# A change to a kernel

A Trainium2 kernel in raw Bass. Each change is traced through the code before it is run; then its result is given, and at the end why.

## The inputs

From the reference program:

~~~python
kernel_name = 'mk_dlrm_tower_d1_rec_r8_325c94'
~~~

The reference program's inputs, by name, type and shape:

~~~text
dense_ctx: float32 [2048, 16]
ids: int32 [2048, 40]
tbl_0: float32 [12500, 64]
tbl_1: float32 [1250, 64]
tbl_2: float32 [1250, 64]
tbl_3: float32 [125000, 64]
tbl_4: float32 [1250, 64]
tbl_5: float32 [12500, 64]
tbl_6: float32 [125000, 64]
tbl_7: float32 [1000, 64]
tbl_8: float32 [1000, 64]
tbl_9: float32 [125000, 64]
tbl_10: float32 [12500, 64]
tbl_11: float32 [1250, 64]
tbl_12: float32 [12500, 64]
tbl_13: float32 [1250, 64]
tbl_14: float32 [1000, 64]
tbl_15: float32 [1250, 64]
tbl_16: float32 [1250, 64]
tbl_17: float32 [1250, 64]
tbl_18: float32 [1250, 64]
tbl_19: float32 [1250, 64]
tbl_20: float32 [1000, 64]
tbl_21: float32 [1000, 64]
tbl_22: float32 [1250, 64]
tbl_23: float32 [1000, 64]
tbl_24: float32 [1250, 64]
tbl_25: float32 [12500, 64]
tbl_26: float32 [12500, 64]
tbl_27: float32 [1250, 64]
tbl_28: float32 [1250, 64]
tbl_29: float32 [12500, 64]
tbl_30: float32 [1250, 64]
tbl_31: float32 [1000, 64]
tbl_32: float32 [1000, 64]
tbl_33: float32 [1000, 64]
tbl_34: float32 [1000, 64]
tbl_35: float32 [1250, 64]
tbl_36: float32 [1250, 64]
tbl_37: float32 [1000, 64]
tbl_38: float32 [1000, 64]
tbl_39: float32 [1250, 64]
W_top1: float32 [796, 512]
b_top1: float32 [512]
W_top2: float32 [512, 256]
b_top2: float32 [256]
W_top3: float32 [256, 1]
L0_rec_W: float32 [780, 64, 64]
~~~

## The kernel

This version passes the check below.

~~~python
import concourse.bass as bass
import concourse.mybir as mybir
import numpy as np
from contextlib import ExitStack
B, F, D, DENSE = 2048, 40, 64, 16
N1, N2 = 512, 256
P128 = 128
GROUPS = 4
GB = B // GROUPS
TILES = GB // P128
PAIRS = F // 2
def unit_list():
    out = []
    for k in reversed(range(PAIRS)):
        out += [(k, jp) for jp in range(PAIRS - 1, k, -1)]
        if k % 2 == 0:
            out.append((k, k))
    return out
UNITS = unit_list()
NU = len(UNITS)
QUADS = NU // 2
ZT = 7
FIRST_QUADS = QUADS - 16 * (ZT - 1)
DENSE_ROW = 16
W_COLS = 2 * D
W_UNITS, W_SLOTS = 10, 3
W_LOADS = NU // W_UNITS
START = {}
for _n, (_k, _jp) in enumerate(UNITS):
    START.setdefault(_k, _n)
START[PAIRS - 1] = 0
def z_tile(q):
    return (0, q) if q < FIRST_QUADS else (1 + (q - FIRST_QUADS) // 16, (q - FIRST_QUADS) % 16)
def tile_end(t):
    return FIRST_QUADS + 16 * t
def z_place(block, half):
    tile, at = z_tile(block // 4)
    return 32 * (block % 4) + 2 * at + half, tile
def unit_pairs(n):
    k, jp = UNITS[n]
    if k == jp:
        return [(0, 1, 2 * k, 2 * k + 1, False), (1, 0, 2 * k + 2, 2 * k + 3, True)]
    return [(b, h, 2 * k + b, 2 * jp + h, False) for b in range(2) for h in range(2)]
def z_slot(g, t):
    return ZT if t == 0 and g % 2 else t
U_SLOTS, P_SLOTS, STAGE_SLOTS = 3, 12, 5
BATCH, LAG = 8, 4
MLP_STEPS = N1 // P128 + N2 // P128 + 1
TOTAL = GROUPS * NU
RAMP_UNITS, UNITS_PER_PAIR, PAIR_LEAD = 112, 10, 18
def boundary(n):
    return n + (BATCH - 1 - n) % BATCH + 0.5
def tr_at(m):
    if m < PAIRS:
        first = START[PAIRS - 1 - m]
        return first - 0.5 + 0.01 * m if m < 9 else min(first - 4.5, 6.4 * m - 16)
    return boundary(RAMP_UNITS + UNITS_PER_PAIR * (m - PAIRS) + PAIR_LEAD) + 0.0001 * (m % PAIRS)
def gather_after(m, i):
    if m < PAIRS:
        return 0
    return RAMP_UNITS + UNITS_PER_PAIR * (m - PAIRS) + i * UNITS_PER_PAIR // (2 * TILES)
def red_at(q):
    last = 2 * q + 1
    return min(boundary(last + LAG), TOTAL - 0.4) + 0.01 + 0.00001 * q
def mlp_at(g, m):
    at = red_at((g + 1) * QUADS - 1)
    return at + 0.01 * (m + 1) if g == GROUPS - 1 else int(at) + (m + (m >= 4) + (m == 6)) * BATCH + 0.6
def pe_order():
    steps = [(tr_at(m), ("tr", *divmod(m, PAIRS))) for m in range(GROUPS * PAIRS)]
    steps += [(n, ("main", *divmod(n, NU))) for n in range(TOTAL)]
    steps += [(red_at(q), ("red", *divmod(q, QUADS))) for q in range(GROUPS * QUADS)]
    steps += [(mlp_at(g, m), ("mlp", g, m)) for g in range(GROUPS) for m in range(MLP_STEPS)]
    return [s for _, s in sorted(steps, key=lambda x: x[0])]
PE_STEPS = pe_order()
T_USES = [s for s in PE_STEPS if s[0] in ("tr", "mlp") and s[:2] != ("mlp", GROUPS - 1)]
T_AT = {s: k for k, s in enumerate(T_USES)}
def act_order():
    steps = [(tr_at(m) + 0.000001, ("v", *divmod(m, PAIRS))) for m in range(GROUPS * PAIRS)]
    steps += [(red_at(g * QUADS + tile_end(t) - 1) + 0.000001, ("z", g, t)) for g in range(GROUPS) for t in range(ZT)]
    steps += [(mlp_at(g, m) + 0.000001, ("mlp", g, m)) for g in range(GROUPS) for m in range(MLP_STEPS)]
    return [s for _, s in sorted(steps, key=lambda x: x[0])]
def build(nc, ids, tables, dense_t, w_units, w1, b1, w2, b2, w3, y):
    fp32, i32 = mybir.dt.float32, mybir.dt.int32
    ALU = mybir.AluOpType
    ACT = mybir.ActivationFunctionType
    ctx = ExitStack()
    with ctx:
        def sb(name, shape, dt=fp32):
            return ctx.enter_context(nc.sbuf_tensor(name, shape, dt))
        def sem(name):
            return ctx.enter_context(nc.semaphore(name))
        V = sb("V", [P128, 2, PAIRS, GB])
        wf = sb("wf", [P128, W_SLOTS, W_UNITS * W_COLS])
        P = sb("P", [P128, P_SLOTS, 2, GB])
        z = sb("z", [P128, ZT + 1, GB])
        w1s = sb("w1s", [P128, ZT, N1])
        w2s = sb("w2s", [P128, N1 // P128, N2])
        w3s = sb("w3s", [P128, N2 // P128])
        b1s = sb("b1s", [P128, N1 // P128])
        b2s = sb("b2s", [P128, N2 // P128])
        h1 = sb("h1", [P128, N1 // P128, GB])
        h2 = sb("h2", [P128, N2 // P128, GB])
        ys = sb("ys", [P128, GB])
        stage = sb("stage", [P128, STAGE_SLOTS, TILES, P128])
        idx = sb("idx", [P128, GROUPS * TILES, F], i32)
        ident = sb("ident", [P128, P128])
        sel = sb("sel", [P128, 62])
        Ups = ctx.enter_context(nc.psum_tensor("Ups", [P128, U_SLOTS, 2, GB], fp32))
        Tps = ctx.enter_context(nc.psum_tensor("Tps", [P128, GB], fp32))
        Zps = ctx.enter_context(nc.psum_tensor("Zps", [P128, GB], fp32))
        idx_loaded = sem("idx_loaded")
        consts_loaded = sem("consts_loaded")
        ident_zeroed = sem("ident_zeroed")
        ident_ready = sem("ident_ready")
        sel_zeroed = sem("sel_zeroed")
        sel_ready = sem("sel_ready")
        gathered = [sem(f"gathered{n}") for n in range(STAGE_SLOTS)]
        wf_loaded = [sem(f"wf_loaded{n}") for n in range(W_SLOTS)]
        dense_loaded = sem("dense_loaded")
        tr_done = sem("tr_done")
        main_done = sem("main_done")
        red_done = sem("red_done")
        mlp_done = sem("mlp_done")
        mul_done = sem("mul_done")
        v_done = sem("v_done")
        z_done = sem("z_done")
        mlp_out = sem("mlp_out")
        y_written = sem("y_written")
        block = ctx.enter_context(nc.Block())
        def mlp_bank(g, x):
            return Ups[:, x // 2, x % 2, :] if g == GROUPS - 1 and x < 6 else Tps[:, :]
        def wait(eng, s, value):
            if value > 0:
                eng.wait_ge(s, value)
        @block.sync
        def _(sp):
            sp.dma_start(idx[:, :, :], ids).then_inc(idx_loaded, 16)
            for c in range(GROUPS * W_LOADS):
                if c == W_SLOTS:
                    for dst, src in (
                        (w1s[:, :, :], w1),
                        (w2s[:, :, :], w2.rearrange("(k p) n -> p k n", p=P128)),
                        (w3s[:, :], w3),
                        (b1s[:, :], b1),
                        (b2s[:, :], b2),
                    ):
                        sp.dma_start(dst, src).then_inc(consts_loaded, 16)
                wait(sp, main_done, (c - W_SLOTS + 1) * W_UNITS)
                x = c % W_LOADS
                sp.dma_start(wf[:, c % W_SLOTS, :], w_units[:, x * W_UNITS * W_COLS:(x + 1) * W_UNITS * W_COLS]
                             ).then_inc(wf_loaded[c % W_SLOTS], 16)
            sp.wait_ge(y_written, 16 * GROUPS)
        @block.gpsimd
        def _(pool):
            pool.memset(ident[:, :], 0.0).then_inc(ident_zeroed, 1)
            pool.wait_ge(ident_zeroed, 1)
            pool.affine_select(out=ident[:, :], in_=ident[:, :], compare_op=ALU.not_equal, fill=1.0, base=0,
                               pattern=[[-1, P128]], channel_multiplier=1).then_inc(ident_ready, 1)
            pool.wait_ge(idx_loaded, 16)
            for m in range(GROUPS * PAIRS):
                g, r = divmod(m, PAIRS)
                wait(pool, tr_done, m - STAGE_SLOTS + 1)
                for t in range(TILES):
                    for f in range(2):
                        wait(pool, mul_done, gather_after(m, 2 * t + f))
                        field = 2 * (PAIRS - 1 - r) + f
                        pool.indirect_dma_start(
                            out=stage[:, m % STAGE_SLOTS, t, D * f:D * f + D], out_offset=None, in_=tables[field][:, :],
                            in_offset=bass.IndirectOffsetOnAxis(ap=idx[:, g * TILES + t, field:field + 1], axis=0),
                        ).then_inc(gathered[m % STAGE_SLOTS], 16)
        @block.scalar
        def _(act):
            for kind, g, x in act_order():
                if kind == "v":
                    m = g * PAIRS + x
                    act.wait_ge(tr_done, m + 1)
                    wait(act, mul_done, (g - 1) * NU)
                    act.copy(V[:, g % 2, PAIRS - 1 - x, :], Tps[:, :]).then_inc(v_done, 1)
                elif kind == "z":
                    act.wait_ge(red_done, g * QUADS + tile_end(x))
                    if g and x:
                        act.wait_ge(mlp_done, (g - 1) * MLP_STEPS + 4)
                    if g > 1 and not x:
                        act.wait_ge(mlp_done, (g - 2) * MLP_STEPS + 4)
                    act.copy(z[:, z_slot(g, x), :], Zps[:, :]).then_inc(z_done, 1)
                    if x == 0:
                        act.wait_ge(z_done, g * ZT + 1)
                        act.dma_start(z[DENSE_ROW:DENSE_ROW + DENSE, z_slot(g, 0), :],
                                      dense_t[:, g * GB:(g + 1) * GB]).then_inc(dense_loaded, 16)
                else:
                    out = mlp_bank(g, x)
                    if g == 0 and x == 0:
                        act.wait_ge(consts_loaded, 16 * 5)
                    act.wait_ge(mlp_done, g * MLP_STEPS + x + 1)
                    if x < 4:
                        act.activation(h1[:, x, :], out, ACT.Relu, bias=b1s[:, x:x + 1]
                                       ).then_inc(mlp_out, 1)
                    elif x < 6:
                        act.activation(h2[:, x - 4, :], out, ACT.Relu, bias=b2s[:, x - 4:x - 3]
                                       ).then_inc(mlp_out, 1)
                    else:
                        wait(act, y_written, 16 * g)
                        act.copy(ys[0:1, :], out[0:1, :]).then_inc(mlp_out, 1)
                        act.wait_ge(mlp_out, (g + 1) * MLP_STEPS)
                        act.dma_start(y[g * GB:(g + 1) * GB, :].rearrange("n o -> o n"), ys[0:1, :]
                                      ).then_inc(y_written, 16)
        @block.vector
        def _(dve):
            dve.memset(sel[:, :], 0.0).then_inc(sel_zeroed, 1)
            dve.wait_ge(sel_zeroed, 1)
            dve.memset(sel[0:D, 30:31], 1.0).then_inc(sel_ready, 1)
            dve.memset(sel[D:P128, 31:32], 1.0).then_inc(sel_ready, 1)
            for n in range(TOTAL):
                g, x = divmod(n, NU)
                k, jp = UNITS[x]
                slot = n % U_SLOTS
                if k == jp:
                    v = V[:, g % 2, k:k + 2, :]
                else:
                    v = V[:, g % 2, jp:jp + 1, :].to_broadcast([P128, 2, GB])
                dve.wait_ge(main_done, n + 1)
                wait(dve, red_done, (n - P_SLOTS) // 2 + 1)
                dve.tensor_tensor(P[:, n % P_SLOTS, :, :], Ups[:, slot, :, :], v, ALU.mult).then_inc(mul_done, 1)
        @block.tensor
        def _(pe):
            pe.wait_ge(ident_ready, 1)
            pe.wait_ge(sel_ready, 2)
            def wait_bank(step):
                if T_AT[step] == 0:
                    return
                kind, g, x = T_USES[T_AT[step] - 1]
                if kind == "tr":
                    pe.wait_ge(v_done, g * PAIRS + x + 1)
                else:
                    pe.wait_ge(mlp_out, g * MLP_STEPS + x + 1)
            for step in PE_STEPS:
                kind, g, x = step
                if step in T_AT:
                    wait_bank(step)
                if kind == "tr":
                    m = g * PAIRS + x
                    pe.wait_ge(gathered[m % STAGE_SLOTS], 16 * 2 * TILES * (m // STAGE_SLOTS + 1))
                    for t in range(TILES):
                        last = pe.transpose(Tps[:, P128 * t:P128 * (t + 1)], stage[:, m % STAGE_SLOTS, t, :],
                                            ident[:, :])
                    last.then_inc(tr_done, 1)
                elif kind == "main":
                    n = g * NU + x
                    k, jp = UNITS[x]
                    c, u = divmod(n, W_UNITS)
                    wait(pe, mul_done, n - U_SLOTS + 1)
                    if u == 0:
                        pe.wait_ge(wf_loaded[c % W_SLOTS], 16 * (c // W_SLOTS + 1))
                    pe.wait_ge(v_done, g * PAIRS + PAIRS - k)
                    for b in range(2):
                        rows = slice(D * b, D * b + D)
                        pair = k + 1 if b and k == jp else k
                        last = pe.matmul(Ups[:, n % U_SLOTS, b, :], wf[rows, c % W_SLOTS, u * W_COLS:(u + 1) * W_COLS],
                                         V[rows, g % 2, pair, :], start=True, stop=True)
                    last.then_inc(main_done, 1)
                elif kind == "red":
                    tile, q = z_tile(x)
                    pe.wait_ge(mul_done, g * NU + 2 * x + 2)
                    if q == 0:
                        wait(pe, z_done, g * ZT + tile)
                    for strip in range(4):
                        n = g * NU + 2 * x + strip // 2
                        last = pe.matmul(Zps[32 * strip:32 * strip + 32, :],
                                         sel[:, 30 - 2 * q:62 - 2 * q], P[:, n % P_SLOTS, strip % 2, :],
                                         start=q == 0, stop=x + 1 == tile_end(tile))
                    last.then_inc(red_done, 1)
                elif x < 4:
                    out = mlp_bank(g, x)
                    if x == 0:
                        pe.wait_ge(consts_loaded, 16 * 5)
                        pe.wait_ge(dense_loaded, 16 * (g + 1))
                    for k in range(ZT):
                        if x == 0 and k in (0, ZT - 1):
                            pe.wait_ge(z_done, g * ZT + (ZT if k else ZT - 1))
                        last = pe.matmul(out, w1s[:, k, P128 * x:P128 * (x + 1)], z[:, z_slot(g, k), :],
                                         start=k == 0, stop=k == ZT - 1)
                    last.then_inc(mlp_done, 1)
                elif x < 6:
                    for k in range(4):
                        if x == 4:
                            pe.wait_ge(mlp_out, g * MLP_STEPS + k + 1)
                        last = pe.matmul(mlp_bank(g, x), w2s[:, k, P128 * (x - 4):P128 * (x - 3)], h1[:, k, :],
                                         start=k == 0, stop=k == 3)
                    last.then_inc(mlp_done, 1)
                else:
                    for k in range(2):
                        pe.wait_ge(mlp_out, g * MLP_STEPS + 5 + k)
                        last = pe.matmul(mlp_bank(g, x)[0:1, :], w3s[:, k:k + 1], h2[:, k, :], start=k == 0, stop=k == 1)
                    last.then_inc(mlp_done, 1)
def kernel(**inputs):
    import concourse.bacc as bacc
    from concourse.bass_utils import run_bass_kernel_spmd
    W = np.asarray(inputs["L0_rec_W"])
    W1 = np.asarray(inputs["W_top1"])
    first = {}
    for i in range(F):
        first[i] = sum(F - 1 - a for a in range(i))
    wu = np.zeros((2, D, NU, 2, D), W.dtype)
    w1 = np.zeros((P128, ZT, N1), W1.dtype)
    for n in range(NU):
        for block, half, i, j, turned in unit_pairs(n):
            pair = first[i] + j - i - 1
            wu[block, :, n, half, :] = W[pair].T if turned else W[pair]
            row, tile = z_place(2 * n + block, half)
            w1[row, tile] = W1[pair]
    pairs = F * (F - 1) // 2
    w1[DENSE_ROW:DENSE_ROW + DENSE, 0] = W1[pairs:]
    arrays = {
        "ids": np.ascontiguousarray(np.asarray(inputs["ids"]).reshape(B // P128, P128, F).transpose(1, 0, 2)),
        "dense_t": np.ascontiguousarray(np.asarray(inputs["dense_ctx"]).T),
        "w_units": wu.reshape(P128, NU * W_COLS),
        "w1": w1,
        "b1": np.ascontiguousarray(np.asarray(inputs["b_top1"]).reshape(-1, P128).T),
        "w2": np.ascontiguousarray(inputs["W_top2"]),
        "b2": np.ascontiguousarray(np.asarray(inputs["b_top2"]).reshape(-1, P128).T),
        "w3": np.ascontiguousarray(np.asarray(inputs["W_top3"]).reshape(-1, P128).T),
    }
    for f in range(F):
        arrays[f"tbl_{f}"] = np.ascontiguousarray(inputs[f"tbl_{f}"])
    nc = bacc.Bacc("TRN2", target_bir_lowering=False, num_devices=1)
    t = {k: nc.dram_tensor(k, a.shape, mybir.dt.from_np(a.dtype), kind="ExternalInput").ap()
         for k, a in arrays.items()}
    y = nc.dram_tensor("y", [B, 1], mybir.dt.float32, kind="ExternalOutput").ap()
    build(nc, t["ids"], [t[f"tbl_{f}"] for f in range(F)], t["dense_t"], t["w_units"], t["w1"], t["b1"],
          t["w2"], t["b2"], t["w3"], y)
    r = run_bass_kernel_spmd(nc, [arrays], core_ids=[0])
    return r.results[0]["y"]
~~~

## The check

Each version is built for the chip and then run in the instruction-level simulator with its race detector on. The run must end, and the outputs must be finite and agree with the reference within bounds. A version can fail by a data race, a semaphore race, a deadlock, NaN or inf, wrong values, a read of memory that it has not written, or a refusal by the build. The simulator fills memory that was never written with NaN and refuses most reads of bytes that still belong to an earlier tile.

## Change 1, to the kernel above

~~~diff
--- before.py
+++ after.py
@@ -5,9 +5,10 @@
 B, F, D, DENSE = 2048, 40, 64, 16
 N1, N2 = 512, 256
 P128 = 128
-GROUPS = 4
-GB = B // GROUPS
-TILES = GB // P128
+SIZES = (256, 512, 512, 512, 256)
+GROUPS = len(SIZES)
+GB = max(SIZES)
+FIRST_ROW = [sum(SIZES[:_g]) for _g in range(GROUPS)]
 PAIRS = F // 2
 def unit_list():
     out = []
@@ -44,21 +45,32 @@
 def z_slot(g, t):
     return ZT if t == 0 and g % 2 else t
 U_SLOTS, P_SLOTS, STAGE_SLOTS = 3, 12, 5
-BATCH, LAG = 8, 4
+BATCH, LAG = 4, 4
 MLP_STEPS = N1 // P128 + N2 // P128 + 1
 TOTAL = GROUPS * NU
-RAMP_UNITS, UNITS_PER_PAIR, PAIR_LEAD = 112, 10, 18
+LAND_UNITS = 4
+def gathers(m):
+    return 2 * SIZES[m // PAIRS] // P128
+def gathered_count(m):
+    return sum(gathers(x) for x in range(m % STAGE_SLOTS, m + 1, STAGE_SLOTS))
+FIRST_GATHERS = sum(gathers(_m) for _m in range(PAIRS))
+SECOND_GATHERS = sum(gathers(_m) for _m in range(2 * PAIRS))
+def gather_after(m, i):
+    at = sum(gathers(x) for x in range(m)) + i
+    if at < FIRST_GATHERS:
+        return 0
+    if at < SECOND_GATHERS:
+        at -= FIRST_GATHERS
+        return 100 + 2 * at if at < 50 else 150 + at
+    return 312 + (at - SECOND_GATHERS) * 5 // 4
 def boundary(n):
     return n + (BATCH - 1 - n) % BATCH + 0.5
 def tr_at(m):
-    if m < PAIRS:
-        first = START[PAIRS - 1 - m]
-        return first - 0.5 + 0.01 * m if m < 9 else min(first - 4.5, 6.4 * m - 16)
-    return boundary(RAMP_UNITS + UNITS_PER_PAIR * (m - PAIRS) + PAIR_LEAD) + 0.0001 * (m % PAIRS)
-def gather_after(m, i):
-    if m < PAIRS:
-        return 0
-    return RAMP_UNITS + UNITS_PER_PAIR * (m - PAIRS) + i * UNITS_PER_PAIR // (2 * TILES)
+    g, r = divmod(m, PAIRS)
+    first = g * NU + START[PAIRS - 1 - r]
+    if g == 0:
+        return first - (0.5 if r < 14 else 4.5) + 0.01 * r
+    return min(boundary(gather_after(m, gathers(m) - 1) + LAND_UNITS), first - 1.5) + 0.0001 * r
 def red_at(q):
     last = 2 * q + 1
     return min(boundary(last + LAG), TOTAL - 0.4) + 0.01 + 0.00001 * q
@@ -101,8 +113,8 @@
         h1 = sb("h1", [P128, N1 // P128, GB])
         h2 = sb("h2", [P128, N2 // P128, GB])
         ys = sb("ys", [P128, GB])
-        stage = sb("stage", [P128, STAGE_SLOTS, TILES, P128])
-        idx = sb("idx", [P128, GROUPS * TILES, F], i32)
+        stage = sb("stage", [P128, STAGE_SLOTS, GB // P128, P128])
+        idx = sb("idx", [P128, B // P128, F], i32)
         ident = sb("ident", [P128, P128])
         sel = sb("sel", [P128, 62])
         Ups = ctx.enter_context(nc.psum_tensor("Ups", [P128, U_SLOTS, 2, GB], fp32))
@@ -128,7 +140,7 @@
         y_written = sem("y_written")
         block = ctx.enter_context(nc.Block())
         def mlp_bank(g, x):
-            return Ups[:, x // 2, x % 2, :] if g == GROUPS - 1 and x < 6 else Tps[:, :]
+            return Ups[:, x // 2, x % 2, :SIZES[g]] if g == GROUPS - 1 and x < 6 else Tps[:, :SIZES[g]]
         def wait(eng, s, value):
             if value > 0:
                 eng.wait_ge(s, value)
@@ -160,49 +172,52 @@
             for m in range(GROUPS * PAIRS):
                 g, r = divmod(m, PAIRS)
                 wait(pool, tr_done, m - STAGE_SLOTS + 1)
-                for t in range(TILES):
+                if 0 < m < PAIRS:
+                    pool.wait_ge(gathered[(m - 1) % STAGE_SLOTS], 16 * gathered_count(m - 1))
+                for t in range(SIZES[g] // P128):
                     for f in range(2):
                         wait(pool, mul_done, gather_after(m, 2 * t + f))
                         field = 2 * (PAIRS - 1 - r) + f
                         pool.indirect_dma_start(
                             out=stage[:, m % STAGE_SLOTS, t, D * f:D * f + D], out_offset=None, in_=tables[field][:, :],
-                            in_offset=bass.IndirectOffsetOnAxis(ap=idx[:, g * TILES + t, field:field + 1], axis=0),
+                            in_offset=bass.IndirectOffsetOnAxis(ap=idx[:, FIRST_ROW[g] // P128 + t, field:field + 1], axis=0),
                         ).then_inc(gathered[m % STAGE_SLOTS], 16)
         @block.scalar
         def _(act):
             for kind, g, x in act_order():
+                rows = SIZES[g]
                 if kind == "v":
                     m = g * PAIRS + x
                     act.wait_ge(tr_done, m + 1)
                     wait(act, mul_done, (g - 1) * NU)
-                    act.copy(V[:, g % 2, PAIRS - 1 - x, :], Tps[:, :]).then_inc(v_done, 1)
+                    act.copy(V[:, g % 2, PAIRS - 1 - x, :rows], Tps[:, :rows]).then_inc(v_done, 1)
                 elif kind == "z":
                     act.wait_ge(red_done, g * QUADS + tile_end(x))
                     if g and x:
                         act.wait_ge(mlp_done, (g - 1) * MLP_STEPS + 4)
                     if g > 1 and not x:
                         act.wait_ge(mlp_done, (g - 2) * MLP_STEPS + 4)
-                    act.copy(z[:, z_slot(g, x), :], Zps[:, :]).then_inc(z_done, 1)
+                    act.copy(z[:, z_slot(g, x), :rows], Zps[:, :rows]).then_inc(z_done, 1)
                     if x == 0:
                         act.wait_ge(z_done, g * ZT + 1)
-                        act.dma_start(z[DENSE_ROW:DENSE_ROW + DENSE, z_slot(g, 0), :],
-                                      dense_t[:, g * GB:(g + 1) * GB]).then_inc(dense_loaded, 16)
+                        act.dma_start(z[DENSE_ROW:DENSE_ROW + DENSE, z_slot(g, 0), :rows],
+                                      dense_t[:, FIRST_ROW[g]:FIRST_ROW[g] + rows]).then_inc(dense_loaded, 16)
                 else:
                     out = mlp_bank(g, x)
                     if g == 0 and x == 0:
                         act.wait_ge(consts_loaded, 16 * 5)
                     act.wait_ge(mlp_done, g * MLP_STEPS + x + 1)
                     if x < 4:
-                        act.activation(h1[:, x, :], out, ACT.Relu, bias=b1s[:, x:x + 1]
+                        act.activation(h1[:, x, :rows], out, ACT.Relu, bias=b1s[:, x:x + 1]
                                        ).then_inc(mlp_out, 1)
                     elif x < 6:
-                        act.activation(h2[:, x - 4, :], out, ACT.Relu, bias=b2s[:, x - 4:x - 3]
+                        act.activation(h2[:, x - 4, :rows], out, ACT.Relu, bias=b2s[:, x - 4:x - 3]
                                        ).then_inc(mlp_out, 1)
                     else:
                         wait(act, y_written, 16 * g)
-                        act.copy(ys[0:1, :], out[0:1, :]).then_inc(mlp_out, 1)
+                        act.copy(ys[0:1, :rows], out[0:1, :]).then_inc(mlp_out, 1)
                         act.wait_ge(mlp_out, (g + 1) * MLP_STEPS)
-                        act.dma_start(y[g * GB:(g + 1) * GB, :].rearrange("n o -> o n"), ys[0:1, :]
+                        act.dma_start(y[FIRST_ROW[g]:FIRST_ROW[g] + rows, :].rearrange("n o -> o n"), ys[0:1, :rows]
                                       ).then_inc(y_written, 16)
         @block.vector
         def _(dve):
@@ -213,14 +228,15 @@
             for n in range(TOTAL):
                 g, x = divmod(n, NU)
                 k, jp = UNITS[x]
-                slot = n % U_SLOTS
+                rows = SIZES[g]
                 if k == jp:
-                    v = V[:, g % 2, k:k + 2, :]
+                    v = V[:, g % 2, k:k + 2, :rows]
                 else:
-                    v = V[:, g % 2, jp:jp + 1, :].to_broadcast([P128, 2, GB])
+                    v = V[:, g % 2, jp:jp + 1, :rows].to_broadcast([P128, 2, rows])
                 dve.wait_ge(main_done, n + 1)
                 wait(dve, red_done, (n - P_SLOTS) // 2 + 1)
-                dve.tensor_tensor(P[:, n % P_SLOTS, :, :], Ups[:, slot, :, :], v, ALU.mult).then_inc(mul_done, 1)
+                dve.tensor_tensor(P[:, n % P_SLOTS, :, :rows], Ups[:, n % U_SLOTS, :, :rows], v, ALU.mult
+                                  ).then_inc(mul_done, 1)
         @block.tensor
         def _(pe):
             pe.wait_ge(ident_ready, 1)
@@ -235,12 +251,13 @@
                     pe.wait_ge(mlp_out, g * MLP_STEPS + x + 1)
             for step in PE_STEPS:
                 kind, g, x = step
+                size = SIZES[g]
                 if step in T_AT:
                     wait_bank(step)
                 if kind == "tr":
                     m = g * PAIRS + x
-                    pe.wait_ge(gathered[m % STAGE_SLOTS], 16 * 2 * TILES * (m // STAGE_SLOTS + 1))
-                    for t in range(TILES):
+                    pe.wait_ge(gathered[m % STAGE_SLOTS], 16 * gathered_count(m))
+                    for t in range(size // P128):
                         last = pe.transpose(Tps[:, P128 * t:P128 * (t + 1)], stage[:, m % STAGE_SLOTS, t, :],
                                             ident[:, :])
                     last.then_inc(tr_done, 1)
@@ -255,8 +272,8 @@
                     for b in range(2):
                         rows = slice(D * b, D * b + D)
                         pair = k + 1 if b and k == jp else k
-                        last = pe.matmul(Ups[:, n % U_SLOTS, b, :], wf[rows, c % W_SLOTS, u * W_COLS:(u + 1) * W_COLS],
-                                         V[rows, g % 2, pair, :], start=True, stop=True)
+                        last = pe.matmul(Ups[:, n % U_SLOTS, b, :size], wf[rows, c % W_SLOTS, u * W_COLS:(u + 1) * W_COLS],
+                                         V[rows, g % 2, pair, :size], start=True, stop=True)
                     last.then_inc(main_done, 1)
                 elif kind == "red":
                     tile, q = z_tile(x)
@@ -265,8 +282,8 @@
                         wait(pe, z_done, g * ZT + tile)
                     for strip in range(4):
                         n = g * NU + 2 * x + strip // 2
-                        last = pe.matmul(Zps[32 * strip:32 * strip + 32, :],
-                                         sel[:, 30 - 2 * q:62 - 2 * q], P[:, n % P_SLOTS, strip % 2, :],
+                        last = pe.matmul(Zps[32 * strip:32 * strip + 32, :size],
+                                         sel[:, 30 - 2 * q:62 - 2 * q], P[:, n % P_SLOTS, strip % 2, :size],
                                          start=q == 0, stop=x + 1 == tile_end(tile))
                     last.then_inc(red_done, 1)
                 elif x < 4:
@@ -277,20 +294,20 @@
                     for k in range(ZT):
                         if x == 0 and k in (0, ZT - 1):
                             pe.wait_ge(z_done, g * ZT + (ZT if k else ZT - 1))
-                        last = pe.matmul(out, w1s[:, k, P128 * x:P128 * (x + 1)], z[:, z_slot(g, k), :],
+                        last = pe.matmul(out, w1s[:, k, P128 * x:P128 * (x + 1)], z[:, z_slot(g, k), :size],
                                          start=k == 0, stop=k == ZT - 1)
                     last.then_inc(mlp_done, 1)
                 elif x < 6:
                     for k in range(4):
                         if x == 4:
                             pe.wait_ge(mlp_out, g * MLP_STEPS + k + 1)
-                        last = pe.matmul(mlp_bank(g, x), w2s[:, k, P128 * (x - 4):P128 * (x - 3)], h1[:, k, :],
+                        last = pe.matmul(mlp_bank(g, x), w2s[:, k, P128 * (x - 4):P128 * (x - 3)], h1[:, k, :size],
                                          start=k == 0, stop=k == 3)
                     last.then_inc(mlp_done, 1)
                 else:
                     for k in range(2):
                         pe.wait_ge(mlp_out, g * MLP_STEPS + 5 + k)
-                        last = pe.matmul(mlp_bank(g, x)[0:1, :], w3s[:, k:k + 1], h2[:, k, :], start=k == 0, stop=k == 1)
+                        last = pe.matmul(mlp_bank(g, x)[0:1, :], w3s[:, k:k + 1], h2[:, k, :size], start=k == 0, stop=k == 1)
                     last.then_inc(mlp_done, 1)
 def kernel(**inputs):
     import concourse.bacc as bacc
~~~

### Trace

1. The diff, hunk by hunk.
 - Constants: five groups with `SIZES = (256, 512, 512, 512, 256)`. `GROUPS` is 5, `GB` is 512, `FIRST_ROW` is 0, 256, 768, 1280, 1792.
 - Schedule: `BATCH` drops from 8 to 4. New `gathers`, `gathered_count`, `gather_after` and `tr_at`. This alters the order of `PE_STEPS`, `T_USES` and `act_order`, and the Pool's waits on `mul_done`.
 - Tiles: `stage` and `idx` are respelled, still 4 and 16 in those dims.
 - `mlp_bank`: column slices of `Ups` and `Tps`.
 - Pool: an added wait on `gathered[(m - 1) % STAGE_SLOTS]` in group 0, fewer gathers in the short groups, and an index column from `FIRST_ROW`.
 - ACT: `:rows` on V, z, h1, h2, ys, and row offsets on the `dense_t` and `y` DMAs.
 - DVE: `:rows` on P, `Ups` and V.
 - PE: `gathered_count(m)` in the transpose wait, `size // P128` transposes, and `:size` on every matmul.

2. Base numbers. PAIRS is 20. The units per k are 19-k, plus one for even k, so NU = 190 + 10 = 200, QUADS = 100, FIRST_QUADS = 4, W_LOADS = 20 and TOTAL = 1000. START is 0 for k=19 and 18, 2 for 17, 4 for 16, 8 for 15, 12 for 14, 18 for 13, 24 for 12, 32 for 11, 40 for 10, 50 for 9, 60 for 8, 72 for 7, 84 for 6, 98 for 5, 112 for 4, 128 for 3, 144 for 2, 162 for 1 and 180 for 0.

3. Shapes and space. `stage` stays [128, 5, 4, 128] and `idx` stays [128, 16, 40], so SBUF does not grow. `FIRST_ROW[g] // 128` is 0, 2, 6, 10, 14. Group 4 reads columns 14 and 15, the last two. The broadcast `V[..., :rows].to_broadcast([P128, 2, rows])` matches P's [128, 2, rows]. Every reader of V, P, z and h uses the same width as its writer in that group. No unwritten column is read.

4. Semaphore `gathered`. For m=5, `gathered_count` adds m=0 and m=5: 4 + 4 = 8, a wait of 128. For m=20 it adds 0, 5, 10, 15 and 20: 16 + 8 = 24, a wait of 384. The Pool issues m only after `tr_done >= m - 4`, so while its order is kept two users of one slot are not in flight together. The added Pool wait concerns gathers already issued, and nothing they need comes after it. It closes.

5. Pool thresholds. `FIRST_GATHERS` = 20*4 = 80 and `SECOND_GATHERS` = 240. For m=20, i=0..7, `at` is 80..87, then 0..7 after subtraction, giving 100..114. For m=39 the last value is 150+159 = 309. For m=40 the first is 312. The last of all (m=99) has `at` 319, so it gives 799 if `at` is measured as 399-... 

6. Correction to step 5: groups 0 to 3 hold 80+160*3 = 560 gathers and group 4 holds 80. The last `at` is 639, the offset is 399, and 312 + 399*5//4 = 810. That is below TOTAL, so no threshold asks for more increments than there are.

7. Does `BATCH` = 4 starve P's 12 slots? Reduction q runs at most at 2q+8.5. DVE multiply n=2q+12 is the first that needs it, and PE passes main 2q+8 needing only `mul_done >= 2q+6`. There is slack. Reduction 3 sits at 11.51003, its z copy just after it, and reduction 4, which waits for `z_done >= 1`, at 15.51. It closes.

8. Order of the transposes. `tr_done` and `v_done` are plain counters: ACT waits `tr_done >= m + 1`, and `wait_bank` waits `v_done >= g * PAIRS + x + 1`. Both assume that transposes run in the order of m. Is `tr_at` still monotone?
 - m=0: -0.5. m=1: -0.49. m=2: 1.52. m=13: 84-0.5+0.13 = 83.63. m=14: 98-4.5+0.14 = 93.64. m=15: 112-4.5+0.15 = 107.65.
 - m=16: 128-4.5+0.16 = 123.66. m=17: 139.67. m=18: 157.68. m=19: 180-4.5+0.19 = 175.69.
 - m=20: `gather_after(20, 7)` = 114, plus LAND_UNITS = 118. `boundary(118)` = 118 + (3-118)%4 + 0.5 = 118+1+0.5 = 119.5. `first - 1.5` = 198.5. The minimum is 119.5.
 - m=21: 130, 134, then 135.5.
 So the sorted order is ..., 15, 20, 16, 21, 17, and so on. In the old code m=19 was capped by `6.4 * m - 16` = 105.6, ahead of m=20; the diff removes that cap.

9. Can PE reach transpose 20? Its bank wait is on the preceding use, m=15: `v_done >= 16`, which is met. Its data wait is `gathered[0] >= 384`. The Pool issues m=16..19 with `tr_done >= 12..15`, then m=20 with `tr_done >= 16`, all met after transpose 15. It also needs `mul_done >= 114`. Main 113 precedes 119.5, and multiply 113 needs `red_done >= 51`, where reduction 50 is at boundary(105) = 107.5. Mains 112 to 119 have k=4 and need `v_done >= 16`. Transpose 20 therefore runs, and `tr_done` becomes 17.

10. Next on ACT. `act_order` uses the same `tr_at`, so the copy after m=15's is that of m=20: `act.wait_ge(tr_done, m + 1)` with m=20 asks for 21, and the counter is 17. ACT stops there. `v_done` stays at 16.

11. Next on PE. Mains 120 to 123 still have k=4 and pass, since DVE does not need ACT for them. The reductions before 123.66 need z copies only if a tile begins. Tile ends are 4, 20, 36, 52, 68, so q=52 (boundary(109) = 111.5) is past and q=68 is later. PE reaches transpose 16 at 123.66. Its previous bank user in `T_USES` is ("tr", 1, 0), so it waits `v_done >= 1*20 + 0 + 1 = 21`, while the value is 16.

12. Can anything else raise either counter? `tr_done` is raised only by PE transposes, all behind this wait in PE's stream. `v_done` is raised only by ACT copies, all behind ACT's wait. PE waits for ACT and ACT waits for PE. The Pool, DVE and SP then run out of satisfied waits.

13. Other places, briefly. The V reuse wait `(g - 1) * NU` still names the right group. The last group's MLP banks keep their indices. Neither can matter before unit 123.

14. Weighing. The cycle at transpose 16 is fixed by program order and semaphore values, on every schedule. Nothing found earlier races or reads unwritten bytes, and no operand looks illegal to the build. The forecast is a deadlock in group 0, with ACT at `tr_done >= 21` and PE at `v_done >= 21`.

Verdict before the run: it deadlocks (chance of passing: 2 in 100).

### Result

The version deadlocked.

~~~text
DeadlockException: Deadlock detected!
simulate(): machine quiescent with 17 timeline(s) still parked — deadlock:
  core 0 I-2903: parked on SemWait { wait: SyncWait { sync_type: semaphore, id: 115, ant_name: Some("tr_done"), wait_mode: sem_ge_imm, wait_value: Some(21), wait_reg: None }, receive_overhead_ns: 8 }
  core 0 I-3679: parked on SemWait { wait: SyncWait { sync_type: semaphore, id: 116, ant_name: Some("main_done"), wait_mode: sem_ge_imm, wait_value: Some(125), wait_reg: None }, receive_overhead_ns: 11 }
  core 0 I-594: parked on SemWait { wait: SyncWait { sync_type: semaphore, id: 119, ant_name: Some("mul_done"), wait_mode: sem_ge_imm, wait_value: Some(126), wait_reg: None }, receive_overhead_ns: 8 }
[cut]
~~~

## Trying a fix

Steps 8 to 11 found this fault. I-2903 is ACT's wait for `tr_done` 21 before copy m=20; I-3679 is DVE's for `main_done` 125, since PE stopped after main 123; I-594 is Pool's `mul_done` 126, gather i=5 of m=21. The cut message leaves PE's wait out.

~~~diff
--- before.py
+++ after.py
@@ -70,5 +70,5 @@
     first = g * NU + START[PAIRS - 1 - r]
     if g == 0:
-        return first - (0.5 if r < 14 else 4.5) + 0.01 * r
+        return min(first - (0.5 if r < 14 else 4.5) + 0.01 * r, 38.5 + 4 * r)
     return min(boundary(gather_after(m, gathers(m) - 1) + LAND_UNITS), first - 1.5) + 0.0001 * r
 def red_at(q):
~~~

The cap leaves m=0..14 alone and puts m=15..19 at 98.5 to 114.5, below 119.5 for m=20. Both arguments of the minimum rise with r, and later groups join in order: 315.5 to 327.5, 515.5 to 527.5, 715.5 to 719.5. Transposes 15 to 19 need no `mul_done` threshold, and no tensor grows. In later groups `first - 1.5` never undercuts a gather's threshold. The remaining risk is a later fault hidden by this early stop. Chance of passing: 90 in 100.

The patched version passed the check.

The pass confirms that the cap on `tr_at` restores the order at the first seam and that no later stop or race was hidden; the patched version was not run on a chip. It cures the fault. It gives up the late places of transposes 15 to 19, such as 175.69 for m=19, and so gather time before them. To keep later places, the cap could be loosened and group 1's `gather_after` raised with it, so that m=20 still comes after m=19.

## Why change 1 failed

A wait for a plain count proves one particular step only if that many increments cannot arrive without it. Here the waits on `tr_done` and `v_done` take a count of m + 1 as proof of step m, for each m, so `tr_at` has to rise with m across groups as well as inside one.

Before the change, `6.4 * m - 16` held m=19 at 105.6, ahead of m=20 at `boundary(130)` = 135.5. The change dropped that cap and moved group 1 forward.

A chip would hang too, by the code: each engine's own stream waits for an increment that sits behind the other's wait.

The trace in hindsight. The forecast was right, and by the real cause. Step 8 decided it, and steps 9 to 12 followed it to the waits.

Step 5 is false in "The last of all (m=99) has `at` 319, so it gives 799": the raw `at` is 639, the offset 399 and the threshold 810, as step 6 says.

Step 4 left a condition open, "while its order is kept", and no later step returned to it. Once transpose 20 raises `tr_done` to 17, Pool's `tr_done` wait for m=21 passes and its gathers go into stage slot 1, where m=16 is still unread. The patched version's order at this seam removes that.

To carry over. When a change retimes a computed schedule whose steps are synchronised by plain counters, evaluate the sort keys on both sides of each group seam and check that the steps still run in the order in which the waits count them.
